# Two-layer graph neural network with edge gathers, segment scans and scatters

A Trainium2 kernel in raw Bass, and a series of changes to it. Each change is traced through the code, then its result is given.

The kernel works through the edges in 60 chunks of 500, in three rotating slots, first for layer 0 and then for layer 1. For each chunk GpSimd gathers node rows by indirect DMA, TensorE transposes and multiplies them, ScalarE copies PSUM to SBUF and applies activations, VectorE runs segment scans, and GpSimd scatters the results to DRAM. At run time `flag` selects a narrow branch, where destination rows, except in the first `WARM` chunks of layer 0, are rebuilt from the resident `node_table` by one-hot matmuls over a window of four blocks, or a wide branch that gathers them. Between and after the edge passes, node chunks are normalised in five slots. Counting semaphores, most with one increment per chunk or 16 per DMA, order the engines, and `pipeline` peels the first two rounds of slots so that early chunks have Python integer indices.

## The inputs

The reference program's inputs, by name, type and shape:

~~~text
x: float32 [30000, 128]
src: int32 [30000]
dst: int32 [30000]
node_vec1: float32 [30000, 1]
L0_gnn_W_fc: float32 [128, 128]
L0_gnn_gamma: float32 [128]
L0_gnn_beta: float32 [128]
L1_gnn_W1: float32 [256, 128]
L1_gnn_b1: float32 [128]
L1_gnn_W2: float32 [128, 1]
L1_gnn_b2: float32 [1]
L1_gnn_gamma: float32 [128]
L1_gnn_beta: float32 [128]
~~~

## The kernel

This version passes the check below. Parts that the changes do not touch are left out, as marked.

~~~python
from contextlib import ExitStack
import concourse.bass as bass
from concourse import mybir
F32 = mybir.dt.float32
BF16 = mybir.dt.bfloat16
I32 = mybir.dt.int32
ALU = mybir.AluOpType
ACT = mybir.ActivationFunctionType
P = 128
EPS = 1e-5
N_CONSTS = 12
BN_STEPS = 7
X_PARTS = 5
BANK_PAIR = [0, 2, 4, 6, 2]
ACT_NORM_FROM = 3
BIG = 1.6e38
PEELED = 2
ROWS = 125
TPC = 4
CHUNK = ROWS * TPC
ESLOTS = 3
NPART = 120
TPN = 5
WINDOW = 4
WARM = 6
NSLOTS = 5
def later(k, n):
    return not isinstance(k, int) or k >= n
def pipeline(eng, count, slots, *stages):
    def step(k, u, i):
        for lag, fn in stages:
            if later(k, lag) and (not isinstance(k, int) or k - lag < count):
                fn(k - lag, (u - lag) % slots, i + (u - lag) // slots)
    for k in range(PEELED * slots):
        step(k, k % slots, k // slots)
    with eng.Fori(PEELED, count // slots) as i:
        for u in range(slots):
            step(i * slots + u, u, i)
    for k in range(count, count + max(lag for lag, _ in stages)):
        step(k, k % slots, k // slots)
def loads_done(i):
    return 16 * (i + 1)
def gnn_two_layers(nc, x, src, dst, snorm, w_fc, gamma0, beta0, w1, b1, w2, b2, gamma1, beta1, out):
    N, D = x.shape
    E = src.shape[0]
    assert N == E and D == P and E % (CHUNK * ESLOTS) == 0
    EC = E // CHUNK
    ET = E // ROWS
    PER_PART = N // NPART
    NCH = PER_PART // TPN
    EROWS = E // NPART
    HALVES = EROWS // ROWS
    assert PER_PART == HALVES * ROWS
    assert HALVES == 2 and NCH % NSLOTS == 0 and PER_PART * NPART == N
    keep_dram = nc.dram_tensor("keep_scratch", (E,), BF16, kind="Internal").ap()
    gate_dram = nc.dram_tensor("gate_scratch", (E,), BF16, kind="Internal").ap()
    hout_dram = nc.dram_tensor("hout_scratch", (N, D), F32, kind="Internal").ap()
    x1_dram = nc.dram_tensor("x1_scratch", (N, D), F32, kind="Internal").ap()
    agg_dram = nc.dram_tensor("agg_scratch", (N, D), F32, kind="Internal").ap()
    rel_dram = nc.dram_tensor("rel_scratch", (E,), F32, kind="Internal").ap()
    first_dram = nc.dram_tensor("first_scratch", (ET,), I32, kind="Internal").ap()
    def node_chunk(table, c):
        return table[bass.ds(c * TPN * NPART, TPN * NPART), :].rearrange("(j p) f -> p j f", p=NPART)
    with ExitStack() as ctx:
        def sb(name, shape, dt=F32):
            return ctx.enter_context(nc.sbuf_tensor(name, shape, dt))
        def sem(name):
            return ctx.enter_context(nc.semaphore(name))
        def sems(name, n):
            return [sem(f"{name}{i}") for i in range(n)]
        psum = ctx.enter_context(nc.psum_tensor("psum", [P, 8 * 512], F32))
        banks = [psum[:, 512 * i:512 * (i + 1)] for i in range(8)]
        CW = TPN * D
        node_table = sb("node_table", [P, NCH * CW])
        def node_cols(c):
            return node_table[:, bass.ds(c * CW, TPN * NPART)]
        def node_rows(c):
            return node_table[0:NPART, bass.ds(c * CW, CW)].rearrange("p (j f) -> p j f", f=D)
        def node_row(c, j):
            return node_table[0:NPART, bass.ds(c * CW + j * D, D)]
        ARENA = 18100
        arena = sb("arena", [P, ARENA])
        def carve(sizes):
            at, views = 0, []
            for n in sizes:
                views.append(arena[:, at:at + n])
                at += n
            assert at <= ARENA, at
            return views
        SRC, DST, END = range(3)
        idx_all = sb("idx_all", [P, EC + ESLOTS, 3, TPC], I32)
        idx_now = sb("idx_now", [P, ESLOTS, 3, TPC], I32)
        ident = sb("ident", [P, P])
        w_fc_sb = sb("w_fc_sb", [P, P])
# ... lines 95 to 103 left out
        be1_row = sb("be1_row", [NPART, D])
        snorm_sb = sb("snorm_sb", [NPART, PER_PART])
        first_row = sb("first_row", [1, ET], I32)
        flag = sb("flag", [1, 1], I32)
        flag_f = sb("flag_f", [1, 1])
        win_i = sb("win_i", [NPART, WINDOW], I32)
        win_f = sb("win_f", [NPART, WINDOW])
        tcol = [sb(f"tcol{i}", [NPART, HALVES]) for i in range(7)]
        tcol_i = [sb(f"tcol_i{i}", [NPART, HALVES], I32) for i in range(2)]
        rel_max = sb("rel_max", [NPART, 1])
        A = carve([EROWS] * 11)
# ... lines 115 to 120 left out
        ZER = max(TPN, TPC) * D
        V = carve([TPC * D] * 9 + [CHUNK] * 5 + [CHUNK + 1] * 3 + [CHUNK] * 9 + [CHUNK // 2] * 3 + [ZER] + [CHUNK] * ESLOTS + [WINDOW * CHUNK])
# ... lines 123 to 134 left out
        rel_t = [v[0:NPART] for v in V[30:33]]
        onehot = V[33][0:NPART].rearrange("p (w e) -> p w e", w=WINDOW)
        NV = carve([TPN * D] * (4 * NSLOTS) + [PER_PART * 6] + [PER_PART] * 6 + [2 * NCH * 6])
        relu_c, exp_c = ([v[:, 0:TPN * NPART] for v in NV[NSLOTS * i:NSLOTS * (i + 1)]] for i in (1, 2))
# ... lines 139 to 163 left out
        first_stored = sem("first_stored")
        first_ready = sem("first_ready")
        max_turned = sem("max_turned")
        flag_step = sem("flag_step")
# ... lines 168 to 171 left out
        def by_width(eng, edge_pass):
            is_narrow = eng.value_load(flag[0:1, 0:1], min_val=0, max_val=1)
            with eng.If(is_narrow == 1):
                edge_pass(True)
            with eng.Else():
                edge_pass(False)
        def gathers_dst(L, k, narrow):
            return not narrow or (L is L0 and isinstance(k, int) and k < WARM)
        def edge_sems(n):
            return dict(
                gathered=sems(f"gathered{n}_", ESLOTS), gates=sems(f"gates{n}_", ESLOTS),
                scattered=sems(f"scattered{n}_", ESLOTS), staged=sem(f"staged{n}"),
                turned=sem(f"turned{n}"), copied=sem(f"copied{n}"), product=sem(f"product{n}"),
                zs_copied=sem(f"zs_copied{n}"), weight=sem(f"weight{n}"), y_turned=sem(f"y_turned{n}"),
                y_rows=sem(f"y_rows{n}"), y_ready=sem(f"y_ready{n}"), logit=sem(f"logit{n}"),
                rel=sems(f"rel{n}_", ESLOTS), onehot=sem(f"onehot{n}"), expanded=sem(f"expanded{n}"), expanded_rows=sem(f"expanded_rows{n}"))
# ... lines 188 to 201 left out
        agg_loaded = sems("agg_loaded", NSLOTS)
        out_stored = sems("out_stored", NSLOTS)
        n2 = {s: sem("n2_" + s) for s in ("att", "xb", "t", "s", "stA", "mvA", "sdA", "rsA", "mbA", "normA", "stB", "mvB", "sdB", "rsB", "mbB", "normB")}
        @block.sync
        def _(sp):
            col = lambda v: v.rearrange("(p o) -> p o", o=1)
            loads = [(src_i, src.rearrange("(p j) -> p j", p=NPART)),
                     (dst_i, dst.rearrange("(p j) -> p j", p=NPART)),
                     (w_fc_sb[:, :], w_fc), (w1_sb[:, :, :], w1.rearrange("(a k) h -> k a h", a=2)),
                     (w2_col[:, :], w2), (b1_col, col(b1)), (b2_col, b2.partition_broadcast(P)),
                     (g0_col, col(gamma0)), (be0_col, col(beta0)),
                     (g1_row[:, :], gamma1.partition_broadcast(NPART)),
                     (be1_row[:, :], beta1.partition_broadcast(NPART)),
                     (snorm_in[:, :, :], snorm.rearrange("(q h p) o -> q h (p o)", h=HALVES, p=NPART))]
            assert len(loads) == N_CONSTS
            for to, fr in loads:
                sp.dma_start(to, fr).then_inc(consts, 16)
            sp.wait_ge(minus_one, 1)
            last = (NPART - 1) * EROWS
            sp.dma_start(nxt_i[0:NPART - 1, :], dst[1:last + 1].rearrange("(p j) -> p j", j=EROWS)).then_inc(shifted, 16)
            sp.dma_start(nxt_i[NPART - 1:NPART, 0:EROWS - 1], dst[last + 1:E].rearrange("(p j) -> p j", p=1)).then_inc(shifted, 16)
            sp.dma_start(prv_i[0:1, 1:EROWS], dst[0:EROWS - 1].rearrange("(p j) -> p j", p=1)).then_inc(shifted, 16)
            sp.dma_start(prv_i[1:NPART, :], dst[EROWS - 1:E - 1].rearrange("(p j) -> p j", j=EROWS)).then_inc(shifted, 16)
            for c in range(X_PARTS):
                w = PER_PART // X_PARTS
                sp.dma_start(node_table[0:NPART, c * w * D:(c + 1) * w * D].rearrange("p (t f) -> p t f", f=D),
                             x[c * w * NPART:(c + 1) * w * NPART, :].rearrange("(t p) f -> p t f", p=NPART)).then_inc(x_resident, 16)
            sp.wait_ge(tables, 6)
            sp.dma_start(keep_dram.rearrange("(p j) -> p j", p=NPART), keep_b).then_inc(gates_stored, 16)
            sp.dma_start(gate_dram.rearrange("(p j) -> p j", p=NPART), gate_b).then_inc(gates_stored, 16)
            sp.wait_ge(rel_ready, 2)
            sp.dma_start(rel_dram.rearrange("(p j) -> p j", p=NPART), rel_f).then_inc(gates_stored, 16)
            sp.dma_start(first_dram.rearrange("(q h) -> q h", h=HALVES), tcol_i[1][:, :]).then_inc(first_stored, 16)
            sp.wait_ge(first_stored, 16)
            sp.dma_start(first_row[:, :], first_dram.rearrange("(o t) -> o t", o=1)).then_inc(first_ready, 16)
            sp.wait_ge(gates_stored, 48)
            sp.wait_ge(zeros_ready, 1)
            def gate_load(L, table, used, zero, narrow):
                def step(k, u, i):
                    if later(k, ESLOTS):
                        sp.wait_ge(used, k - ESLOTS + 1)
                        sp.nop(nofuse=True)
                    sp.dma_start(gate_t[u][:, 0:CHUNK], table[bass.ds(k * CHUNK, CHUNK)].partition_broadcast(P)).then_inc(L["gates"][u], 16)
                    if narrow:
                        if later(k, ESLOTS):
                            sp.wait_ge(L["onehot"], k - ESLOTS + 1)
                            sp.nop(nofuse=True)
                        sp.dma_start(rel_t[u], rel_dram[bass.ds(k * CHUNK, CHUNK)].partition_broadcast(NPART)).then_inc(L["rel"][u], 16)
                    if zero is not None:
                        sp.dma_start(zero[bass.ds(k * CHUNK, CHUNK), :].rearrange("(p t) f -> p t f", t=TPN),
                                     zeros[0:CHUNK // TPN, 0:CW].rearrange("p (t f) -> p t f", f=D)).then_inc(agg_zeroed, 16)
                return step
            sp.wait_ge(flag_step, 2)
            by_width(sp, lambda narrow: pipeline(sp, EC, ESLOTS, (0, gate_load(L0, gate_dram, gmax_ready, agg_dram, narrow))))
            for u in range(ESLOTS):
                sp.wait_ge(L0["scattered"][u], 16 * TPC * (EC // ESLOTS))
            def hout_load(c, u, i):
                if later(c, NSLOTS):
                    sp.wait_ge(scaled, c - NSLOTS + 1)
                sp.dma_start(nx[u], node_chunk(hout_dram, c)).then_inc(hout_loaded[u], 16)
            pipeline(sp, NCH, NSLOTS, (0, hout_load))
            def x_load(c, u, i):
                if later(c, NSLOTS):
                    sp.wait_ge(s_ready, c - NSLOTS + 1)
                sp.dma_start(nx[u], node_chunk(x, c)).then_inc(x_loaded[u], 16)
            sp.wait_ge(scaled, NCH)
            pipeline(sp, NCH, NSLOTS, (0, x_load))
            with sp.Fori(0, NCH) as c:
                sp.wait_ge(norm_dve, c + 1)
                sp.wait_ge(norm_act, c + 1)
                sp.dma_start(node_chunk(x1_dram, c), node_rows(c)).then_inc(x1_stored, 16)
            by_width(sp, lambda narrow: pipeline(sp, EC, ESLOTS, (0, gate_load(L1, keep_dram, L1["y_ready"], None, narrow))))
            for u in range(ESLOTS):
                sp.wait_ge(L1["scattered"][u], 16 * TPC * (EC // ESLOTS))
            def agg_load(c, u, i):
                if later(c, NSLOTS):
                    sp.wait_ge(n2["normA"], c - NSLOTS + 1)
                sp.dma_start(nx[u], node_chunk(agg_dram, c)).then_inc(agg_loaded[u], 16)
            def out_store(c, u, i):
                sp.wait_ge(n2["normB"], c + 1)
                sp.dma_start(node_chunk(out, c), no[u]).then_inc(out_stored[u], 16)
            pipeline(sp, NCH, NSLOTS, (0, agg_load), (4, out_store))
            for u in range(NSLOTS):
                sp.wait_ge(out_stored[u], 16 * (NCH // NSLOTS))
        @block.gpsimd
        def _(pool):
            pool.memset(nxt_i, -1)
            pool.memset(prv_i, -1).then_inc(minus_one, 1)
# ... lines 290 to 292 left out
            pool.affine_select(out=ident[:, :], in_=ident[:, :], compare_op=ALU.not_equal, fill=1.0, base=0,
                               pattern=[[-1, P]], channel_multiplier=1).then_inc(ident_ready, 1)
            pool.iota(win_i[:, :], pattern=[[NPART, WINDOW]], base=0, channel_multiplier=1).then_inc(win_ready, 1)
            def gather(L, table, k, u, i, narrow):
                if later(k, ESLOTS):
                    pool.wait_ge(L["turned"], k - ESLOTS + 1)
                    pool.nop(nofuse=True)
                if later(k, 2 * ESLOTS):
                    pool.wait_ge(L["scattered"][u], (i - 1) * 16 * TPC)
                pool.tensor_copy(idx_now[0:ROWS, u, :, :],
                                 idx_all[0:ROWS, bass.ds(k, 1), :, :].rearrange("r o n t -> r (o n) t")).then_inc(L["staged"], 1)
                pool.wait_ge(L["staged"], k + 1)
                pool.nop(nofuse=True)
                ends = [(SRC, rows_s)] + [(DST, rows_d)] * gathers_dst(L, k, narrow)
                for t in range(TPC):
                    for n, rows in ends:
                        pool.indirect_dma_start(
                            out=rows[u][0:ROWS, t, :], out_offset=None, in_=table,
                            in_offset=bass.IndirectOffsetOnAxis(ap=idx_now[0:ROWS, u, n, t:t + 1], axis=0),
                        ).then_inc(L["gathered"][u], 16)
            def scatter(L, table, k, u):
                pool.wait_ge(L["y_rows"], k + 1)
                pool.nop(nofuse=True)
                for t in range(TPC):
                    pool.indirect_dma_start(
                        out=table, out_offset=bass.IndirectOffsetOnAxis(ap=idx_now[0:ROWS, u, END, t:t + 1], axis=0),
                        in_=rows_y[u][0:ROWS, t, :], in_offset=None, bounds_check=N - 1, oob_is_err=False,
                    ).then_inc(L["scattered"][u], 16)
            def edge_pass(L, table, result, zeroed, chunks, narrow):
# ... lines 322 to 331 left out
                for u in range(ESLOTS):
                    pool.wait_ge(L["scattered"][u], (EC // ESLOTS - 1) * 16 * TPC)
                    pool.tensor_copy(idx_now[0:ROWS, u, END, :], idx_all[0:ROWS, EC + u, END, :]).then_inc(L["staged"], 1)
                    pool.wait_ge(L["staged"], EC + u + 1)
# ... lines 336 to 338 left out
            pool.wait_ge(max_turned, 2)
            pool.wait_ge(flag_step, 2)
            by_width(pool, lambda narrow: edge_pass(L0, x, hout_dram, hout_zeroed, NCH, narrow))
            pool.wait_ge(x1_stored, 16 * NCH)
            by_width(pool, lambda narrow: edge_pass(L1, x1_dram, agg_dram, agg_zeroed, EC, narrow))
            def add_rows(c, u, i):
                pool.wait_ge(agg_loaded[u], loads_done(i))
                pool.nop(nofuse=True)
                pool.tensor_tensor(nx[u], nx[u], node_rows(c), ALU.add).then_inc(n2["att"], 1)
                if later(c, NSLOTS):
                    pool.wait_ge(n2["mvB"], c - NSLOTS + 1)
                    pool.nop(nofuse=True)
                pool.tensor_tensor(ne[u], node_rows(c), be1_row[:, :].unsqueeze(1).to_broadcast([NPART, TPN, D]), ALU.add).then_inc(n2["xb"], 1)
            pipeline(pool, NCH, NSLOTS, (0, add_rows))
        @block.tensor
        def _(pe):
            pe.wait_ge(ident_ready, 1)
            pe.wait_ge(consts, 16 * N_CONSTS)
            pe.wait_ge(tables, 3)
            for n, tab in enumerate((src_f, dst_f, end_f)):
                for h in range(HALVES):
                    mm = pe.transpose(banks[n][0:ROWS, h * NPART:(h + 1) * NPART],
                                      tab[:, h * ROWS:(h + 1) * ROWS], ident[0:NPART, 0:NPART])
                mm.then_inc(idx_turned, 1)
            pe.transpose(banks[3][:, 0:P], w_fc_sb[:, :], ident[:, :]).then_inc(idx_turned, 1)
            pe.wait_ge(rel_ready, 3)
            pe.transpose(banks[4][0:1, 0:NPART], rel_max[:, :], ident[0:NPART, 0:NPART]).then_inc(max_turned, 1)
            for h in range(HALVES):
                mm = pe.transpose(banks[5][0:NPART, h * ROWS:(h + 1) * ROWS], snorm_in[:, h, :], ident[0:ROWS, 0:ROWS])
            mm.then_inc(max_turned, 1)
            def expand(L, narrow):
                def stage(k, u, i):
                    if gathers_dst(L, k, narrow):
                        if narrow:
                            if k == WARM - 1:
                                pe.wait_ge(x_resident, 16 * X_PARTS)
                            pe.nop(nofuse=True).then_inc(L["expanded"], 1)
                        return
                    pe.wait_ge(L["onehot"], k + 1)
                    if later(k, 1):
                        pe.wait_ge(L["expanded_rows"], k)
                    for t in range(TPC):
                        first = pe.value_load(first_row[0:1, bass.ds(k * TPC + t, 1)], min_val=0, max_val=PER_PART - WINDOW)
                        for w in range(WINDOW):
                            mm = pe.matmul(banks[5][0:ROWS, t * D:(t + 1) * D], onehot[:, w, t * ROWS:(t + 1) * ROWS],
                                           node_table[0:NPART, bass.ds((first + w) * D, D)], start=(w == 0), stop=(w == WINDOW - 1))
                    mm.then_inc(L["expanded"], 1)
                return stage
            def turn(L, k, u, i, narrow):
                if gathers_dst(L, k, narrow):
                    pe.wait_ge(L["gathered"][u], (i + 1) * 32 * TPC)
                else:
                    warm = WARM // ESLOTS if L is L0 else 0
                    pe.wait_ge(L["gathered"][u], (i + 1 + warm) * 16 * TPC)
                    pe.wait_ge(L["expanded_rows"], k + 1)
                if later(k, 1):
                    pe.wait_ge(L["copied"], k)
                for bank, rows in ((0, rows_s), (1, rows_d)):
                    for t in range(TPC):
                        mm = pe.transpose(banks[bank][:, t * ROWS:(t + 1) * ROWS], rows[u][0:ROWS, t, :], ident[0:ROWS, 0:ROWS])
                mm.then_inc(L["turned"], 1)
            def turn_back(L, k, ys):
                pe.wait_ge(L["y_ready"], k + 1)
                if later(k, 1):
                    pe.wait_ge(L["y_rows"], k)
                for t in range(TPC):
                    mm = pe.transpose(banks[4][0:ROWS, t * D:(t + 1) * D], ys[:, t * ROWS:(t + 1) * ROWS], ident[:, :])
                mm.then_inc(L["y_turned"], 1)
            def step0(k, u, i, narrow):
                turn(L0, k, u, i, narrow)
                pe.wait_ge(L0["copied"], k + 1)
                if later(k, 1):
                    pe.wait_ge(L0["zs_copied"], k)
                    pe.wait_ge(e_ready, k)
                pe.matmul(banks[2][:, 0:CHUNK], w_fcT[:, :], xsT, start=True, stop=True)
                pe.matmul(banks[3][:, 0:CHUNK], w_fcT[:, :], xdT, start=True, stop=True).then_inc(L0["product"], 1)
                if later(k, 1):
                    turn_back(L0, k - 1, y_t)
            pe.wait_ge(idx_ready, 4)
            def edge_pass0(narrow):
                pipeline(pe, EC, ESLOTS, (0, expand(L0, narrow)), (1, lambda k, u, i: step0(k, u, i, narrow)))
                turn_back(L0, EC - 1, y_t)
            pe.wait_ge(flag_step, 2)
            pe.wait_ge(first_ready, 16)
            by_width(pe, edge_pass0)
            def turn_nodes(c, u, i):
                pe.wait_ge(scaled, c + 1)
                if later(c, 2):
                    pe.wait_ge(kept, c - 1)
                pair = BANK_PAIR[u]
                for j in range(TPN):
                    mm = pe.transpose(banks[pair + j // 3][:, (j % 3) * NPART:(j % 3 + 1) * NPART],
                                      nv[u][:, j, :], ident[0:NPART, 0:NPART])
                mm.then_inc(node_turned, 1)
            pe.wait_ge(L0["y_rows"], EC)
            pipeline(pe, NCH, NSLOTS, (0, turn_nodes))
            def turn_elu(c, u, i):
                pe.wait_ge(elu_ready, c + 1)
                if later(c, 2):
                    pe.wait_ge(s_ready, c - 1)
                pair = BANK_PAIR[u]
                for j in range(TPN):
                    mm = pe.transpose(psum[0:NPART, pair * 512 + j * D:pair * 512 + (j + 1) * D],
                                      relu_c[u][:, j * NPART:(j + 1) * NPART], ident[:, :])
                mm.then_inc(elu_turned, 1)
            pipeline(pe, NCH, NSLOTS, (0, turn_elu))
            def step1(k, u, i, narrow):
                turn(L1, k, u, i, narrow)
                pe.wait_ge(L1["copied"], k + 1)
                if later(k, 1):
                    pe.wait_ge(L1["zs_copied"], k)
                pe.matmul(banks[2][:, 0:CHUNK], w1_sb[:, 0, :], xsT, start=True, stop=False)
                pe.matmul(banks[2][:, 0:CHUNK], w1_sb[:, 1, :], xdT, start=False, stop=True).then_inc(L1["product"], 1)
                if later(k, 1):
                    turn_back(L1, k - 1, aggT[(u - 1) % ESLOTS])
                pe.wait_ge(L1["zs_copied"], k + 1)
                if later(k, 1):
                    pe.wait_ge(L1["weight"], k)
                pe.matmul(banks[3][:, 0:CHUNK], w2_wide[:, :], hid, start=True, stop=True).then_inc(L1["logit"], 1)
            pe.wait_ge(s_ready, NCH)
            def edge_pass1(narrow):
                pipeline(pe, EC, ESLOTS, (0, expand(L1, narrow)), (1, lambda k, u, i: step1(k, u, i, narrow)))
                turn_back(L1, EC - 1, aggT[(EC - 1) % ESLOTS])
            by_width(pe, edge_pass1)
        @block.scalar
        def _(act):
# ... lines 465 to 467 left out
            def copy_expanded(L, narrow):
                def stage(k, u, i):
                    if not narrow:
                        return
                    if gathers_dst(L, k, narrow):
                        act.nop(nofuse=True).then_inc(L["expanded_rows"], 1)
                        return
                    act.wait_ge(L["expanded"], k + 1)
                    if later(k, ESLOTS):
                        act.wait_ge(L["turned"], k - ESLOTS + 1)
                    act.copy(rows_d[u][0:ROWS], banks[5][0:ROWS, :].rearrange("p (t f) -> p t f", f=D)).then_inc(L["expanded_rows"], 1)
                return stage
            def copy_in(L, k, free, lag):
                act.wait_ge(L["turned"], k + 1)
                if later(k, lag):
                    act.wait_ge(free, k + 1 - lag)
                act.copy(xsT, banks[0][:, 0:CHUNK])
                act.copy(xdT, banks[1][:, 0:CHUNK]).then_inc(L["copied"], 1)
            def copy_rows(L, k, u, i):
                act.wait_ge(L["y_turned"], k + 1)
                if later(k, ESLOTS):
                    act.wait_ge(L["scattered"][u], i * 16 * TPC)
                act.copy(rows_y[u][0:ROWS], banks[4][0:ROWS, :].rearrange("p (t f) -> p t f", f=D)).then_inc(L["y_rows"], 1)
            def step0(k, u, i):
                copy_in(L0, k, L0["product"], 1)
                act.wait_ge(L0["product"], k + 1)
                if later(k, 1):
                    act.wait_ge(w_ready, k)
                act.copy(zsT, banks[2][:, 0:CHUNK]).then_inc(L0["zs_copied"], 1)
                if later(k, 1):
                    copy_rows(L0, k - 1, (u - 1) % ESLOTS, i if u else i - 1)
                act.wait_ge(delta_ready, k + 1)
                if later(k, 1):
                    act.wait_ge(num_ready, k)
                act.activation(c_t, delta, ACT.Relu).then_inc(act_step, 1)
                act.activation(ex_t, delta, ACT.Relu, scale=-1.0).then_inc(act_step, 1)
                act.wait_ge(act_step, 2 * k + 2)
                act.activation(c_t, c_t, ACT.Exp, scale=-1.0)
                act.activation(ex_t, ex_t, ACT.Exp, scale=-1.0).then_inc(exps_ready, 1)
            def edge_pass0(narrow):
                pipeline(act, EC, ESLOTS, (0, copy_expanded(L0, narrow)), (1, step0))
                copy_rows(L0, EC - 1, (EC - 1) % ESLOTS, EC // ESLOTS - 1)
# ... lines 510 to 512 left out
            def keep_cols(c, u, i):
                act.wait_ge(node_turned, c + 1)
                pair = BANK_PAIR[u]
                act.copy(node_table[:, bass.ds(c * CW, 3 * NPART)], banks[pair][:, 0:3 * NPART])
                act.copy(node_table[:, bass.ds(c * CW + 3 * NPART, 2 * NPART)], banks[pair + 1][:, 0:2 * NPART]).then_inc(kept, 1)
            pipeline(act, NCH, NSLOTS, (0, keep_cols))
            act.wait_ge(bn_step, 1)
            act.activation(sd_col, mv0[:, 1:2], ACT.Sqrt, bias=eps_col).then_inc(bn_sqrt, 1)
            act.wait_ge(bn_step, BN_STEPS)
            def elu(c, u, i):
                if later(c, NSLOTS):
                    act.wait_ge(elu_turned, c - NSLOTS + 1)
                act.activation(exp_c[u], node_cols(c), ACT.Relu, scale=na_col, bias=nb_col).then_inc(neg_ready, 1)
                act.activation(relu_c[u], node_cols(c), ACT.Relu, scale=a_col, bias=b_col).then_inc(pos_ready, 1)
                act.wait_ge(neg_ready, c + 1)
                act.activation(exp_c[u], exp_c[u], ACT.Exp, scale=-1.0).then_inc(exp_ready, 1)
# ... lines 529 to 532 left out
            with act.Fori(0, NCH) as c:
                for j in range(ACT_NORM_FROM, TPN):
                    row = node_row(c, j)
                    a = act.activation(row, row, ACT.Identity, bias=mb1[:, bass.ds(c * TPN + j, 1)], scale=rstd1[:, bass.ds(c * TPN + j, 1)])
                a.then_inc(norm_act, 1)
            def step1(k, u, i):
# ... lines 539 to 550 left out
            def edge_pass1(narrow):
                pipeline(act, EC, ESLOTS, (0, copy_expanded(L1, narrow)), (1, step1))
                copy_rows(L1, EC - 1, (EC - 1) % ESLOTS, EC // ESLOTS - 1)
            by_width(act, edge_pass1)
            def root(mv, rs, ready, done):
                def stage(c, u, i):
                    act.wait_ge(ready, c + 1)
                    act.activation(rs[:, u, :], mv[:, u, :, 1:2].rearrange("p j o -> p (j o)"), ACT.Sqrt, bias=eps_n[:, :]).then_inc(done, 1)
                return stage
            def norm_a(c, u, i):
                act.wait_ge(n2["mbA"], c + 1)
                if later(c, NSLOTS):
                    act.wait_ge(n2["normB"], c - NSLOTS + 1)
                for j in range(TPN):
                    last = act.activation(nv[u][:, j, :], nx[u][:, j, :], ACT.Identity, bias=mbA[:, u, j:j + 1], scale=rsA[:, u, j:j + 1])
                last.then_inc(n2["normA"], 1)
            def norm_b(c, u, i):
                act.wait_ge(n2["mbB"], c + 1)
                if later(c, NSLOTS):
                    act.wait_ge(out_stored[u], 16 * i)
                for j in range(TPN):
                    last = act.activation(no[u][:, j, :], nv[u][:, j, :], ACT.Identity, bias=mbB[:, u, j:j + 1], scale=rsB[:, u, j:j + 1])
                last.then_inc(n2["normB"], 1)
# ... lines 574 to 576 left out
        def _(dve):
# ... lines 578 to 590 left out
            dve.tensor_copy(w2_wide[:, :], w2_col[:, 0:1].to_broadcast([P, P])).then_inc(tables, 1)
            for n, first in ((SRC, 0), (DST, 0), (END, ESLOTS)):
                dve.wait_ge(idx_turned, n + 1)
                for h in range(HALVES):
                    last = dve.tensor_copy(idx_all[0:ROWS, first:first + EC, n, h::HALVES],
                                           banks[n][0:ROWS, h * NPART:(h + 1) * NPART].rearrange("r (k t) -> r k t", k=EC))
                last.then_inc(idx_ready, 1)
# ... lines 598 to 601 left out
            def link(ins, n):
                ins.then_inc(first_step, 1)
                dve.wait_ge(first_step, n)
# ... lines 605 to 611 left out
            link(dve.tensor_tensor(first_f, first_f, high, ALU.add), 8)
            link(dve.tensor_scalar(first_f, first_f, float(PER_PART - WINDOW), None, ALU.min), 9)
            dve.tensor_copy(tcol_i[1][:, :], first_f).then_inc(rel_ready, 1)
            link(dve.tensor_scalar(first_node, first_f, float(NPART), None, ALU.mult), 10)
            dve.tensor_tensor(rel_f.rearrange("p (h r) -> p h r", h=HALVES), dst_f.rearrange("p (h r) -> p h r", h=HALVES),
                              first_node.unsqueeze(2).to_broadcast([NPART, HALVES, ROWS]), ALU.subtract).then_inc(rel_ready, 1)
            dve.wait_ge(rel_ready, 2)
            dve.tensor_reduce(rel_max[:, :], rel_f, mybir.AxisListType.X, ALU.max).then_inc(rel_ready, 1)
            dve.wait_ge(win_ready, 1)
            dve.tensor_copy(win_f[:, :], win_i[:, :]).then_inc(rel_ready, 1)
            dve.wait_ge(max_turned, 1)
            dve.tensor_reduce(flag_f[:, :], banks[4][0:1, 0:NPART], mybir.AxisListType.X, ALU.max).then_inc(flag_step, 1)
            dve.wait_ge(flag_step, 1)
            dve.tensor_scalar(flag[:, :], flag_f[:, :], float(WINDOW * NPART), None, ALU.is_lt).then_inc(flag_step, 1)
            dve.wait_ge(max_turned, 2)
            dve.tensor_copy(snorm_sb[:, :].rearrange("p (q h) -> p h q", h=HALVES),
                            banks[5][0:NPART, 0:PER_PART].rearrange("p (h q) -> p h q", h=HALVES)).then_inc(snorm_ready, 1)
            dve.wait_ge(rel_ready, 4)
            dve.wait_ge(snorm_ready, 1)
# ... lines 631 to 634 left out
            def make_onehot(L, narrow):
                def stage(k, u, i):
                    if not narrow:
                        return
                    dve.wait_ge(L["rel"][u], loads_done(i))
                    if gathers_dst(L, k, narrow):
                        dve.nop(nofuse=True).then_inc(L["onehot"], 1)
                        return
                    if later(k, 1):
                        dve.wait_ge(L["expanded"], k)
                    dve.tensor_tensor(onehot, rel_t[u].unsqueeze(1).to_broadcast([NPART, WINDOW, CHUNK]),
                                      win_f[:, :].unsqueeze(2).to_broadcast([NPART, WINDOW, CHUNK]), ALU.is_equal).then_inc(L["onehot"], 1)
                return stage
            def step0(k, u, i):
                dve.wait_ge(L0["zs_copied"], k + 1)
                dve.tensor_tensor(e_t, banks[3][:, 0:CHUNK], zsT, ALU.mult).then_inc(e_ready, 1)
                prev = gmax[(u - 1) % ESLOTS]
                first = not later(k, 1)
                if not first:
                    dve.wait_ge(gmax_ready, k)
                    dve.tensor_copy(gmax[u][:, 0:1], prev[:, CHUNK:CHUNK + 1]).then_inc(carry_ready, 1)
                dve.wait_ge(e_ready, k + 1)
                dve.wait_ge(L0["gates"][u], loads_done(i))
                dve.tensor_tensor_scan(gmax[u][:, 1:CHUNK + 1], e_t, gate_t[u][:, 0:CHUNK],
                                       -BIG if first else prev[:, CHUNK:CHUNK + 1], ALU.max, ALU.min).then_inc(gmax_ready, 1)
                dve.wait_ge(carry_ready, k + 1)
                dve.wait_ge(gmax_ready, k + 1)
                dve.tensor_tensor(delta, e_t, gmax[u][:, 0:CHUNK], ALU.subtract).then_inc(delta_ready, 1)
                dve.wait_ge(exps_ready, k + 1)
                d, dp = den[u], den[(u - 1) % ESLOTS]
                q, qp = num[u], num[(u - 1) % ESLOTS]
                dve.tensor_tensor(e_t, ex_t, zsT, ALU.mult).then_inc(w_ready, 1)
                dve.tensor_tensor_scan(d, c_t, ex_t, 0.0 if first else dp[:, CHUNK - 1:CHUNK], ALU.mult, ALU.add).then_inc(den_ready, 1)
                dve.wait_ge(w_ready, k + 1)
                dve.tensor_tensor_scan(q, c_t, e_t, 0.0 if first else qp[:, CHUNK - 1:CHUNK], ALU.mult, ALU.add).then_inc(num_ready, 1)
                dve.wait_ge(den_ready, k + 1)
                dve.wait_ge(num_ready, k + 1)
                if later(k, 1):
                    dve.wait_ge(L0["y_turned"], k)
                dve.reciprocal(y_t, d).then_inc(rec_ready, 1)
                dve.wait_ge(rec_ready, k + 1)
                dve.tensor_tensor(y_t, q, y_t, ALU.mult).then_inc(L0["y_ready"], 1)
            by_width(dve, lambda narrow: pipeline(dve, EC, ESLOTS, (0, make_onehot(L0, narrow)), (1, step0)))
            HALF = TPN * NPART // 2
            def stats(c, u, i):
                dve.wait_ge(kept, c + 1)
                for h in range(2):
                    last = dve.bn_stats(st0[:, bass.ds(2 * c + h, 1), :].rearrange("p o s -> p (o s)"),
                                        node_table[:, bass.ds(c * CW + h * HALF, HALF)])
                last.then_inc(stats0, 1)
            def scale_rows(c, u, i):
                dve.wait_ge(hout_loaded[u], loads_done(i))
                if later(c, NSLOTS):
                    dve.wait_ge(node_turned, c - NSLOTS + 1)
                dve.tensor_tensor(nv[u], nx[u], snorm_sb[:, bass.ds(c * TPN, TPN)].unsqueeze(2).to_broadcast([NPART, TPN, D]), ALU.mult).then_inc(scaled, 1)
            pipeline(dve, NCH, NSLOTS, (0, scale_rows), (2, stats))
            dve.wait_ge(stats0, NCH)
# ... lines 692 to 704 left out
            def add_exp(c, u, i):
                dve.wait_ge(exp_ready, c + 1)
                dve.tensor_tensor(relu_c[u], relu_c[u], exp_c[u], ALU.add).then_inc(elu_ready, 1)
            def finish_rows(c, u, i):
                dve.wait_ge(elu_turned, c + 1)
                dve.wait_ge(x_loaded[u], loads_done(i))
                pair = BANK_PAIR[u]
                dve.scalar_tensor_tensor(out=node_rows(c), in0=psum[0:NPART, pair * 512:pair * 512 + CW].rearrange("p (j f) -> p j f", f=D),
                                         scalar=-1.0, in1=nx[u], op0=ALU.add, op1=ALU.add).then_inc(s_ready, 1)
                dve.wait_ge(s_ready, c + 1)
                for j in range(TPN):
                    last = dve.bn_stats(st1[:, bass.ds(c * TPN + j, 1), :].rearrange("p o s -> p (o s)"), node_row(c, j))
                last.then_inc(stats1, 1)
            pipeline(dve, NCH, NSLOTS, (0, add_exp), (1, finish_rows))
# ... lines 719 to 733 left out
            with dve.Fori(0, NCH) as c:
                for j in range(ACT_NORM_FROM):
                    row = node_row(c, j)
                    a = dve.tensor_scalar(row, row, rstd1[:, bass.ds(c * TPN + j, 1)], mb1[:, bass.ds(c * TPN + j, 1)], ALU.mult, ALU.add)
                a.then_inc(norm_dve, 1)
            def step1(k, u, i):
                dve.wait_ge(L1["weight"], k + 1)
                if later(k, 1):
                    dve.wait_ge(L1["y_ready"], k)
                dve.tensor_tensor(msg, att_w, xsT, ALU.mult).then_inc(msg_ready, 1)
                dve.wait_ge(msg_ready, k + 1)
                dve.wait_ge(L1["gates"][u], loads_done(i))
                if later(k, ESLOTS):
                    dve.wait_ge(L1["y_turned"], k - ESLOTS + 1)
                dve.tensor_tensor_scan(aggT[u], gate_t[u][:, 0:CHUNK], msg,
                                       0.0 if not later(k, 1) else aggT[(u - 1) % ESLOTS][:, CHUNK - 1:CHUNK], ALU.mult, ALU.add).then_inc(L1["y_ready"], 1)
            by_width(dve, lambda narrow: pipeline(dve, EC, ESLOTS, (0, make_onehot(L1, narrow)), (1, step1)))
            def row_stats(rows, st, mv, c, u, st_sem, mv_sem):
                for j in range(TPN):
                    last = dve.bn_stats(st[:, u, j, :], rows[:, j, :])
                last.then_inc(st_sem, 1)
                dve.wait_ge(st_sem, c + 1)
                dve.nop(nofuse=True)
                for j in range(TPN):
                    last = dve.bn_aggr(mv[:, u, j, :], st[:, u, j, :])
                last.then_inc(mv_sem, 1)
            def stats_a(c, u, i):
                dve.wait_ge(n2["att"], c + 1)
                row_stats(nx[u], st2, mvA, c, u, n2["stA"], n2["mvA"])
            def scale_shift(mv, rs, mb, sd_sem, rs_sem, mb_sem):
                def stage(c, u, i):
                    dve.wait_ge(sd_sem, c + 1)
                    dve.reciprocal(rs[:, u, :], rs[:, u, :]).then_inc(rs_sem, 1)
                    dve.wait_ge(rs_sem, c + 1)
                    dve.scalar_tensor_tensor(out=mb[:, u, :], in0=mv[:, u, :, 0:1].rearrange("p j o -> p (j o)"), scalar=-1.0,
                                             in1=rs[:, u, :], op0=ALU.mult, op1=ALU.mult).then_inc(mb_sem, 1)
                return stage
            def stats_b(c, u, i):
                dve.wait_ge(n2["normA"], c + 1)
                dve.tensor_tensor(nv[u], nv[u], g1_row[:, :].unsqueeze(1).to_broadcast([NPART, TPN, D]), ALU.mult).then_inc(n2["t"], 1)
                dve.wait_ge(n2["xb"], c + 1)
                dve.wait_ge(n2["t"], c + 1)
                dve.tensor_tensor(nv[u], nv[u], ne[u], ALU.add).then_inc(n2["s"], 1)
                dve.wait_ge(n2["s"], c + 1)
                row_stats(nv[u], st3, mvB, c, u, n2["stB"], n2["mvB"])
            pipeline(dve, NCH, NSLOTS, (0, stats_a), (1, scale_shift(mvA, rsA, mbA, n2["sdA"], n2["rsA"], n2["mbA"])),
                     (2, stats_b), (3, scale_shift(mvB, rsB, mbB, n2["sdB"], n2["rsB"], n2["mbB"])))
_INS = ["x", "src", "dst", "node_vec1", "L0_gnn_W_fc", "L0_gnn_gamma", "L0_gnn_beta", "L1_gnn_W1", "L1_gnn_b1",
        "L1_gnn_W2", "L1_gnn_b2", "L1_gnn_gamma", "L1_gnn_beta"]
def kernel(**inputs):
    import numpy as _np
    import concourse.bacc as _bacc
    from concourse import mybir as _mybir
    from concourse.bass_utils import run_bass_kernel_spmd as _run
    nc = _bacc.Bacc("TRN2", target_bir_lowering=False, num_devices=1)
    arrays, args = {}, []
    for name in _INS:
        a = _np.ascontiguousarray(inputs[name])
        arrays[f"in_{name}"] = a
        args.append(nc.dram_tensor(f"in_{name}", a.shape, _mybir.dt.from_np(a.dtype), kind="ExternalInput").ap())
    out = nc.dram_tensor("out_0", inputs["x"].shape, _mybir.dt.float32, kind="ExternalOutput").ap()
# ... lines 795 to 798 left out
~~~

## The check

Each version is built for the chip and then run in the instruction-level simulator with its race detector on. The run must end, and the outputs must be finite and agree with the reference within bounds. A version can fail by a data race (a PSUM bank conflict among them), a semaphore race, a deadlock, NaN or inf, wrong values, a read of memory that it has not written, or a refusal by the build. The simulator fills memory that was never written with NaN and refuses most reads of bytes that still belong to an earlier tile.

## Change 1, to the kernel above

~~~diff
--- before.py
+++ after.py
@@ -419,7 +419,6 @@
                 pipeline(pe, EC, ESLOTS, (0, expand(L0, narrow)), (1, lambda k, u, i: step0(k, u, i, narrow)))
                 turn_back(L0, EC - 1, y_t)
             pe.wait_ge(flag_step, 2)
-            pe.wait_ge(first_ready, 16)
             by_width(pe, edge_pass0)
             def turn_nodes(c, u, i):
                 pe.wait_ge(scaled, c + 1)
~~~

The change removes the tensor engine's wait on `first_ready` ahead of its first edge pass, leaving the wait on `flag_step`. Two things are to be checked: whether the copy of `banks[5]` into `snorm_sb` has finished before the first matmul of `expand` writes that bank, and whether some remaining wait guarantees that the DMA into `first_row` has landed before the first `pe.value_load` in `expand`.

`snorm_sb` is filled by a VectorE copy of `banks[5]` that raises `snorm_ready`, and VectorE runs `dve.wait_ge(snorm_ready, 1)` before its edge pass. `expand` writes bank 5 only after `pe.wait_ge(L["onehot"], k + 1)`, and `make_onehot` raises that count inside the edge pass. The first place holds.

SP's load of `first_row` raises `first_ready` by 16, and the deleted line consumed it. SP goes on to `sp.wait_ge(gates_stored, 48)` and closes on `out_stored`; PE goes on from `flag_step`, which VectorE raises. The bytes themselves do arrive in time. The first `pe.value_load` is at chunk 6, behind `onehot` 7, which follows VectorE's wait for chunk 0's 128-partition gate load. The Trainium skill's DMA page puts such a load on all 16 engines, and each engine's increment lands only after its earlier writes. By that page the loads from `first_row` would read landed data.

The 16 increments of `first_ready`, however, now have no engine waiting behind them when the program ends. The check counts that as a semaphore race.

Verdict: it fails with a semaphore race.

Result: the version failed with a semaphore race.

~~~text
SemaphoreRace: The program ends on core 0 but no engine of the core is ordered after these semaphore increments. Wait for each on core 0 before the program ends (a plain Pool drain also waits for Pool's own DMAs):
  semaphore $116 first_ready: SP (I-81) (incremented it to 16)
~~~

## Change 2, to the kernel above

~~~diff
--- before.py
+++ after.py
@@ -377,8 +377,10 @@
                     pe.wait_ge(L["onehot"], k + 1)
                     if later(k, 1):
                         pe.wait_ge(L["expanded_rows"], k)
-                    for t in range(TPC):
-                        first = pe.value_load(first_row[0:1, bass.ds(k * TPC + t, 1)], min_val=0, max_val=PER_PART - WINDOW)
+                    _, firsts = nc.values_load_multi_w_load_instructions(
+                        first_row[0:1, bass.ds(k * TPC, TPC)], engines=(mybir.EngineType.PE,), min_val=0, max_val=PER_PART - WINDOW,
+                        skip_runtime_bounds_check_because="VectorE bounds it")
+                    for t, first in enumerate(firsts):
                         for w in range(WINDOW):
                             mm = pe.matmul(banks[5][0:ROWS, t * D:(t + 1) * D], onehot[:, w, t * ROWS:(t + 1) * ROWS],
                                            node_table[0:NPART, bass.ds((first + w) * D, D)], start=(w == 0), stop=(w == WINDOW - 1))
~~~

The change replaces the four separate `pe.value_load` calls in `expand` by one multi-value load of `TPC` entries of `first_row`, with the runtime bounds check skipped. Two things are to be checked: whether each value in `firsts` stays in its own PE register until the matmuls that use it are issued, and whether every entry of `first_row` lies between 0 and `PER_PART - WINDOW`.

`firsts` holds `TPC` = 4 values, one per column of `first_row[0:1, bass.ds(k * TPC, TPC)]`, loaded with `engines=(mybir.EngineType.PE,)`, the engine that issues the matmuls. `enumerate(firsts)` pairs value t with output columns `t * D` and with the one-hot columns `t * ROWS`. All four values stay live until their four matmuls each, and the build through `_bacc.Bacc` allocates the registers, so four live values keep one each. The loads stand behind `pe.wait_ge(first_ready, 16)`, and the row is written once, so they read landed data.

`first_f` passes through `ALU.min` with `float(PER_PART - WINDOW)` = 246 before `tcol_i[1]` is stored and reloaded as `first_row`. The highest slice then ends at (246 + 3) × 128 + 128 = 32000, which is exactly the table's `NCH * CW` = 50 × 640. The last chunk reads entries 236 to 239 of 240. The printed lines do not show the lower bound, but entry `k * TPC + t` still feeds matmul group t, and the lines that produce the entries are untouched, so every `node_table` address equals the one in the passing kernel. Skipping the bounds check alters no value.

Verdict: it passes the check.

Result: the version passed the check.

## Change 3, to the kernel above

~~~diff
--- before.py
+++ after.py
@@ -240,7 +240,6 @@
                 def step(k, u, i):
                     if later(k, ESLOTS):
                         sp.wait_ge(used, k - ESLOTS + 1)
-                        sp.nop(nofuse=True)
                     sp.dma_start(gate_t[u][:, 0:CHUNK], table[bass.ds(k * CHUNK, CHUNK)].partition_broadcast(P)).then_inc(L["gates"][u], 16)
                     if narrow:
                         if later(k, ESLOTS):
~~~

The change removes the `sp.nop` between the wait on `used` and the load of `gate_t[u]` in `gate_load`. Two things are to be checked: whether that wait, with its loop-computed count, still builds and holds back the `dma_start` that follows it directly, and whether the count awaited on `gmax_ready` or `L1["y_ready"]` covers the last read of `gate_t[u]` by the chunk `ESLOTS` earlier.

`sp.wait_ge(used, k - ESLOTS + 1)` has a literal count for chunks 3 to 5 and a loop-computed one from chunk 6. `hout_load`, on the same engine and through the same `pipeline`, already places `sp.wait_ge(scaled, c - NSLOTS + 1)` directly before a `dma_start` with a loop-computed address, so this form builds. The Trainium skill's DMA page states that a semaphore wait is taken on the issuing sequencer before dispatch. SP therefore hands out the load of `gate_t[u]` only after the count is reached; the `sp.nop` between them carried no increment and no wait of its own.

In layer 0 `gmax_ready` rises by one when the `tensor_tensor_scan` that reads `gate_t[u]` completes. Chunk k - 3 brings it to k - 2, the awaited count: chunk 3 awaits 1, which is chunk 0's scan. In layer 1 `L1["y_ready"]` rises by one at the scan in `step1` that takes `gate_t[u][:, 0:CHUNK]`, with the same arithmetic. VectorE is a strict FIFO, so that count covers every earlier scan, and the slot is free when its load starts.

Verdict: it passes the check.

Result: the version passed the check.

## Change 4, to the kernel above

~~~diff
--- before.py
+++ after.py
@@ -245,7 +245,6 @@
                     if narrow:
                         if later(k, ESLOTS):
                             sp.wait_ge(L["onehot"], k - ESLOTS + 1)
-                            sp.nop(nofuse=True)
                         sp.dma_start(rel_t[u], rel_dram[bass.ds(k * CHUNK, CHUNK)].partition_broadcast(NPART)).then_inc(L["rel"][u], 16)
                     if zero is not None:
                         sp.dma_start(zero[bass.ds(k * CHUNK, CHUNK), :].rearrange("(p t) f -> p t f", t=TPN),
~~~

The change removes the `sp.nop` between the wait on `L["onehot"]` and the load of `rel_t[u]` in the narrow branch of `gate_load`. Two things are to be checked: whether the awaited count means that `make_onehot` has finished with `rel_t[u]` for the chunk `ESLOTS` earlier, and whether the wait, with its loop-computed count, still builds and holds back the `dma_start` now directly behind it.

`make_onehot` raises `L["onehot"]` once per chunk. In layer 0 chunks 0 to 5 raise it with a `dve.nop` that reads nothing, behind `dve.wait_ge(L["rel"][u], loads_done(i))`, so the slot's earlier load has landed. From chunk 6 on, and throughout layer 1, the increment sits on the `tensor_tensor` that reads `rel_t[u]` and fires when it completes. Chunk k - 3 therefore brings the count to k - 2, which is `k - ESLOTS + 1`. Chunk 9 awaits 7, and increment 7 is chunk 6's comparison; the six nops all come earlier and cannot stand in for it. Slot `u` is free at that count.

The wait has a literal count for chunks 3 to 5 and a loop-computed one afterwards. `x_load` runs `sp.wait_ge(s_ready, c - NSLOTS + 1)` straight before a loop-addressed `dma_start` on SP, so the pair builds. By the Trainium skill's DMA page the issuing sequencer takes the wait before it dispatches the DMA. The load of `rel_t[u]` thus stays behind the count, and the deleted `sp.nop` held no semaphore action.

Verdict: it passes the check.

Result: the version passed the check.
